# Row-maximum stage of attention on the Vector engine: a fused masked add-and-max for the second query chunk, a constant mask tile, and smaller block and output rings

A Trainium2 kernel in raw Bass, reviewed for correctness before it was run.

## The reference

~~~python
import numpy as np
import jax
import jax.numpy as jnp
def _softmax(x, axis=-1):
    return jax.nn.softmax(x, axis=axis)
def _gelu(x):
    return jax.nn.gelu(x, approximate=True)
def _silu(x):
    return jax.nn.silu(x)
def _sigmoid(x):
    return jax.nn.sigmoid(x)
def _layernorm(x, axis=-1, eps=1e-05):
    m = jnp.mean(x, axis=axis, keepdims=True)
    v = jnp.var(x, axis=axis, keepdims=True)
    return (x - m) / jnp.sqrt(v + eps)
def _scatter_add(tgt, idx, src, axis=0):
    return tgt.at[idx].add(src)
def _segment_sum(src, seg, n):
    return jax.ops.segment_sum(src, seg, n)
kernel_name = 'mk_seq_preln_d1_jaxref_r4_bb7288'
def setup_inputs(seed: int=0):
    np.random.seed(seed)
    _w = jnp.asarray
    def _L0_attn_setup():
        import jax, jax.numpy as jnp
        import numpy as np
        import math
        IN_DIM = 256
        LATENT_DIM = 64
        OUT_DIM = 256
        def _kaiming(key, fan_out, fan_in):
            std = math.sqrt(2.0 / fan_in)
            return jax.random.normal(key, (fan_out, fan_in), dtype=jnp.float32) * std
        key = jax.random.key(seed)
        kx, kt, kp, kg = jax.random.split(key, 4)
        x = jax.random.normal(kx, (8, 1024, IN_DIM), dtype=jnp.float32)
        W_theta = _kaiming(kt, LATENT_DIM, IN_DIM)
        W_phi = _kaiming(kp, LATENT_DIM, IN_DIM)
        W_g = _kaiming(kg, OUT_DIM, IN_DIM)
        return {'x': x, 'W_theta': W_theta, 'W_phi': W_phi, 'W_g': W_g}
    _L0_attn_in = _L0_attn_setup()
    def _L0_ffn_setup():
        import jax, jax.numpy as jnp
        import numpy as np
        HID = 256
        NH = 16
        NKV = 4
        HD = HID // NH
        E = 8
        TOPK = 2
        FFN = 512
        EPS = 1e-05
        THETA = 10000.0
        def _rmsnorm(x, w):
            var = jnp.mean(x * x, axis=-1, keepdims=True)
            return x * jax.lax.rsqrt(var + EPS) * w
        def _rope_tables(S):
            inv_freq = 1.0 / THETA ** (jnp.arange(0, HD, 2, dtype=jnp.float32) / HD)
            freqs = jnp.arange(S, dtype=jnp.float32)[:, None] * inv_freq[None, :]
            emb = jnp.concatenate([freqs, freqs], axis=-1)
            return (jnp.cos(emb), jnp.sin(emb))
        def _apply_rope(t, cos, sin):
            t1, t2 = jnp.split(t, 2, axis=-1)
            rot = jnp.concatenate([-t2, t1], axis=-1)
            return t * cos[None, :, None, :] + rot * sin[None, :, None, :]
        key = jax.random.key(seed)
        ks = jax.random.split(key, 6)
        B, S = (1, 512)
        x = jax.random.normal(ks[0], (B, S, HID), dtype=jnp.float32)
        wqkv = jax.random.normal(ks[1], ((NH + 2 * NKV) * HD, HID), dtype=jnp.float32) * 0.02
        wo = jax.random.normal(ks[2], (HID, NH * HD), dtype=jnp.float32) * 0.02
        gate_w = jax.random.normal(ks[3], (E, HID), dtype=jnp.float32) * 0.02
        w13 = jax.random.normal(ks[4], (E, 2 * FFN, HID), dtype=jnp.float32) * 0.02
        w2 = jax.random.normal(ks[5], (E, HID, FFN), dtype=jnp.float32) * 0.02
        return {'x': x, 'ln1_w': jnp.ones((HID,), jnp.float32), 'ln2_w': jnp.ones((HID,), jnp.float32), 'wqkv': wqkv, 'wo': wo, 'gate_w': gate_w, 'w13': w13, 'w2': w2}
    _L0_ffn_in = _L0_ffn_setup()
    _d = {'L0_attn_x': _L0_attn_in['x'], 'L0_attn_W_theta': _L0_attn_in['W_theta'], 'L0_attn_W_phi': _L0_attn_in['W_phi'], 'L0_attn_W_g': _L0_attn_in['W_g'], 'L0_ffn_ln1_w': _L0_ffn_in['ln1_w'], 'L0_ffn_ln2_w': _L0_ffn_in['ln2_w'], 'L0_ffn_wqkv': _L0_ffn_in['wqkv'], 'L0_ffn_wo': _L0_ffn_in['wo'], 'L0_ffn_gate_w': _L0_ffn_in['gate_w'], 'L0_ffn_w13': _L0_ffn_in['w13'], 'L0_ffn_w2': _L0_ffn_in['w2']}
    _x0 = _d['L0_attn_x']
    _d['L0_attn_x'] = jax.random.normal(jax.random.fold_in(jax.random.key(seed), 1), (4, 1024, 256), dtype=_x0.dtype)
    del _x0
    return _d
def reference(L0_attn_x, L0_attn_W_theta, L0_attn_W_phi, L0_attn_W_g, L0_ffn_ln1_w, L0_ffn_ln2_w, L0_ffn_wqkv, L0_ffn_wo, L0_ffn_gate_w, L0_ffn_w13, L0_ffn_w2):
    def _L0_attn_ref(x, W_theta, W_phi, W_g):
        import jax, jax.numpy as jnp
        import numpy as np
        import math
        IN_DIM = 256
        LATENT_DIM = 64
        OUT_DIM = 256
        def _kaiming(key, fan_out, fan_in):
            std = math.sqrt(2.0 / fan_in)
            return jax.random.normal(key, (fan_out, fan_in), dtype=jnp.float32) * std
        theta_x = jnp.einsum('bnf,lf->bnl', x, W_theta)
        phi_x = jnp.einsum('bnf,lf->bnl', x, W_phi)
        fun_g_x = jnp.einsum('bnf,of->bno', x, W_g)
        scale = 1.0 / math.sqrt(IN_DIM)
        att = jnp.einsum('bnl,bml->bnm', theta_x, phi_x) * scale
        return jnp.einsum('bnm,bmo->bno', att, fun_g_x)
    def _L0_ffn_ref(x, ln1_w, ln2_w, wqkv, wo, gate_w, w13, w2):
        import jax, jax.numpy as jnp
        import numpy as np
        HID = 256
        NH = 16
        NKV = 4
        HD = HID // NH
        E = 8
        TOPK = 2
        FFN = 512
        EPS = 1e-05
        THETA = 10000.0
        def _rmsnorm(x, w):
            var = jnp.mean(x * x, axis=-1, keepdims=True)
            return x * jax.lax.rsqrt(var + EPS) * w
        def _rope_tables(S):
            inv_freq = 1.0 / THETA ** (jnp.arange(0, HD, 2, dtype=jnp.float32) / HD)
            freqs = jnp.arange(S, dtype=jnp.float32)[:, None] * inv_freq[None, :]
            emb = jnp.concatenate([freqs, freqs], axis=-1)
            return (jnp.cos(emb), jnp.sin(emb))
        def _apply_rope(t, cos, sin):
            t1, t2 = jnp.split(t, 2, axis=-1)
            rot = jnp.concatenate([-t2, t1], axis=-1)
            return t * cos[None, :, None, :] + rot * sin[None, :, None, :]
        B, S, _ = x.shape
        h = _rmsnorm(x, ln1_w)
        qkv = jnp.einsum('bsh,oh->bso', h, wqkv)
        q = qkv[..., :NH * HD].reshape(B, S, NH, HD)
        k = qkv[..., NH * HD:(NH + NKV) * HD].reshape(B, S, NKV, HD)
        v = qkv[..., (NH + NKV) * HD:].reshape(B, S, NKV, HD)
        cos, sin = _rope_tables(S)
        q = _apply_rope(q, cos, sin)
        k = _apply_rope(k, cos, sin)
        groups = NH // NKV
        k = jnp.repeat(k, groups, axis=2)
        v = jnp.repeat(v, groups, axis=2)
        scale = HD ** (-0.5)
        scores = jnp.einsum('bqhd,bkhd->bhqk', q, k) * scale
        causal = jnp.tril(jnp.ones((S, S), dtype=bool))
        scores = jnp.where(causal[None, None], scores, jnp.finfo(scores.dtype).min)
        probs = jax.nn.softmax(scores, axis=-1)
        attn = jnp.einsum('bhqk,bkhd->bqhd', probs, v).reshape(B, S, NH * HD)
        x = x + jnp.einsum('bso,ho->bsh', attn, wo)
        h = _rmsnorm(x, ln2_w).reshape(-1, HID)
        T = h.shape[0]
        logits = jnp.einsum('th,eh->te', h, gate_w)
        rprobs = jax.nn.softmax(logits.astype(jnp.float32), axis=-1)
        topw, topi = jax.lax.top_k(rprobs, TOPK)
        topw = topw / jnp.sum(topw, axis=-1, keepdims=True)
        wfull = jnp.zeros((T, E), jnp.float32).at[jnp.arange(T)[:, None], topi].set(topw)
        wfull = wfull.astype(h.dtype)
        out = jnp.zeros((T, HID), h.dtype)
        for e in range(E):
            w1 = w13[e, :FFN]
            w3 = w13[e, FFN:]
            g = jax.nn.silu(h @ w1.T) * (h @ w3.T)
            out = out + jnp.einsum('tf,hf->th', g, w2[e]) * wfull[:, e:e + 1]
        return x + out.reshape(B, S, HID)
    x = L0_attn_x
    x = x + _L0_attn_ref(_layernorm(x, axis=-1), L0_attn_W_theta, L0_attn_W_phi, L0_attn_W_g)
    x = x + _L0_ffn_ref(_layernorm(x, axis=-1), L0_ffn_ln1_w, L0_ffn_ln2_w, L0_ffn_wqkv, L0_ffn_wo, L0_ffn_gate_w, L0_ffn_w13, L0_ffn_w2)
    return x
_drawn_inputs = setup_inputs
def setup_inputs(seed=0):
    import zlib
    import numpy as np
    out = dict(_drawn_inputs(seed))
    spreads = {'L0_ffn_ln1_w': (1.0, 0.6), 'L0_ffn_ln2_w': (1.0, 0.6)}
    factors = {'L0_ffn_wqkv': 8.0,
     'L0_ffn_wo': 8.0,
     'L0_ffn_gate_w': 8.0,
     'L0_ffn_w13': 8.0,
     'L0_ffn_w2': 8.0}
    for name, (base, spread) in spreads.items():
        noise = np.random.default_rng([zlib.crc32(name.encode()), seed]).standard_normal(out[name].shape)
        drawn = base * np.exp(spread * noise) if base else spread * noise
        out[name] = jnp.asarray(drawn.astype(out[name].dtype))
    for name, factor in factors.items():
        out[name] = (out[name] * factor).astype(out[name].dtype)
    return out
~~~

## The kernel before

This version passed the check below.

Parts that the change does not touch are left out, as marked.

~~~python
from collections import deque
from contextlib import ExitStack
import numpy as np
import concourse.bass as bass
from concourse import mybir
F32 = mybir.dt.float32
BF16 = mybir.dt.bfloat16
I32 = mybir.dt.int32
U32 = mybir.dt.uint32
ALU = mybir.AluOpType
ACT = mybir.ActivationFunctionType
AX = mybir.AxisListType
P = 128
NBATCH, SEQ, D = 4, 1024, 256
KD = D // P
TPB = SEQ // P
NTILE = NBATCH * TPB
LATENT = 64
NH, NKV, HD = 16, 4, 16
GRP = NH // NKV
QK = (NH + NKV) * HD
QKV = (NH + 2 * NKV) * HD
NE, TOPK, FFN = 8, 2, 512
KF = FFN // P
EPS = 1e-5
CH = 512
QR = SEQ // CH
TPR = CH // P
THETA = 10000.0
HK = NKV * HD // 2
KPARTS = (3, 2, 1)
STACK = sum(KPARTS) * HD
NMAX = 2
NPACK = 1 + GRP
MASKED = -1e38
NSTACK = 3
GROUPS = ((0,), (1,), (2,), (3,))
RW = D + 2
NOWHERE = 1 << 20
PAD_BLOCKS = 4
NBLK, NYOUT, NLABEL = 4, 3, 8
NSLOT, NGATED = 4, 4
LAST = len(GROUPS) - 1
def split_rows():
    blocks, left = [], [0]
    for gi, g in enumerate(GROUPS):
        n = left[-1] + TOPK * len(g) * SEQ
        blocks.append((n + NE * (P - 1)) // P if gi == LAST else -(-(n - NE * (P - 1)) // P))
        left.append(n - blocks[-1] * P)
    return blocks, left[:-1]
NB, LEFT = split_rows()
NLEFT = max(LEFT) // P
assert all(n in (0, NLEFT * P) for n in LEFT)
MOST = 16
assert all(LEFT[gi] + len(g) * SEQ <= MOST * P for gi, g in enumerate(GROUPS))
WORK = [(gi, c) for gi in range(len(GROUPS)) for c in range(NB[gi])]
STAGED = sum(NB[:2])
HEAD_GROUPS = [(b, g) for b in range(NBATCH) for g in range(NKV)]
def max_units(r):
    if r:
        return [(jj, hh, 1, CH, (jj + 1) * P) for jj in range(TPR) for hh in range(GRP)]
    units = []
    for jj in range(TPR):
        w = (jj + 1) * P
        nh = GRP if jj < 2 else 2
        units += [(jj, h0, nh, w if jj < 2 else CH, w) for h0 in range(0, GRP, nh)]
    return units
def max_banks(r, u):
    return 1 if not r and max_units(r)[u][0] == 0 else 2
def heads_in(r, kt):
    n = min(GRP, CH // (CH - max(kt * P - r * CH, 0)))
    return n, range(0, GRP, n)
KEYS = ((0, 1, 2, 3), (4, 0, 5, 1, 6, 2, 7, 3))
def all_scored(b, g, r, kt):
    return ("score", b, g, r, kt, heads_in(r, kt)[1][-1])
RSQRT_STEPS = 11
NORM1_STEPS, NORM2_STEPS, NORM3_STEPS = RSQRT_STEPS + 2, RSQRT_STEPS + 3, RSQRT_STEPS + 1
PROJECT_DUE = ((-900, -800), (-2, 24), (8, 36), (20, 48))
# ... lines 79 to 84 left out
LATENCY = 0.15
LANDING = {"load_x": 6.0, "x1_store": 5.0, "x1_load": 6.0, "split_store": 3.2, "stack": 3.5, "maxT": 2.0, "pack": 3.0, "recip_store": 3.5, "spread": 8.0, "base_store": 4.0,
           "fill": 6.0, "carry": 7.0, "w13": 8.0, "w2": 8.0, "scatter": 4.5, "fetch": 5.0, "down": 3.5}
WORK_OF = {
# ... lines 89 to 101 left out
def work_of(step):
# ... lines 103 to 121 left out
    if stage == "up":
        took = 1.75 if at[0] < STAGED else 1.85
        return (("PE", took), ("DVE", 0.72)) if at[1] else (("PE", took), ("ACT", 0.62), ("DVE", 0.72))
    return WORK_OF[stage]
ENGINES = ("PE", "DVE", "ACT", "POOL", "SP")
RING = 7
IN_RING = ("pair", "xnT", "gram", "square", "x1", "hT", "v", "k_mm", "q1_mm", "q2_mm", "max", "maxT", "score", "wo", "h2T", "gate", "rank",
           "blockT", "up", "gatedT", "down")
WARM, WINDOW, WARM_TOOK, WARM_FROM = 0.8, 3.4, 0.22, 12.0
AHEAD = {"DVE": 1.7, "ACT": 1.9}
def plan():
# ... lines 133 to 139 left out
    NEVER = 1e9
# ... lines 141 to 303 left out
    FILLS = [("fill", i) for i in range(-(-NB[LAST] // PAD_BLOCKS))]
# ... lines 305 to 307 left out
    KTS = sum((r + 1) * TPR for r in range(QR))
    WHOLE = NKV * KTS
# ... lines 310 to 366 left out
    LATER = 1e5
    END = NBATCH * WHOLE
# ... lines 369 to 403 left out
    def ready_at(step):
        ready = 0.0
        for s in needs(step):
            if s not in done:
                return None
            ready = max(ready, done[s] + LATENCY)
        return ready
    def keep_warm(until):
        while True:
# ... lines 413 to 427 left out
            worked.append((at, clock["PE"]))
    heads = [next(s, None) for s in streams]
    known = [None] * len(streams)
    progress, now = -1000.0, 0.0
    while any(heads) or any(q for e in ENGINES for q in pending[e].values()):
        best = None
        picks = {}
        for engine in ENGINES:
            free = max(clock[engine], now)
            for queue in pending[engine].values():
                if queue:
# ... lines 439 to 443 left out
                    if engine not in picks or key < picks[engine][0]:
                        picks[engine] = key, start, None, due, step, i
        for n, head in enumerate(heads):
            if head is None:
                continue
            due, step = head
            if lazy[n] and due > progress:
                continue
            if known[n] is None:
                if len(step) > 1 and count.get(step[0], 0) < per_batch.get(step[0], 0) * step[1]:
                    continue
                known[n] = ready_at(step)
                if known[n] is None:
                    continue
            chain = work_of(step)
# ... lines 459 to 472 left out
        for engine, pick in picks.items():
            if best is None or pick[1] < best[1][1]:
                best = engine, pick
        engine, (_, start, n, due, step, i) = best
# ... lines 477 to 485 left out
        if i == 0:
            steps.append(step)
            count[step[0]] = count.get(step[0], 0) + 1
            heads[n], known[n] = next(streams[n], None), None
            if in_ring and not (step[0] == "gram" and step[2]):
                place[step] = seat(step)
# ... lines 492 to 522 left out
def mega_kernel(nc, x, wtheta, wphi, wgT, ln1, ln2, wqkvT, woT, gateT, w13T, w2T,
                rope_q, rope_k, eye, tri, ids, out):
    with ExitStack() as ctx:
# ... lines 526 to 529 left out
        def sb(name, shape, dt=F32):
            return ctx.enter_context(nc.sbuf_tensor(name, shape, dt))[:]
# ... lines 532 to 544 left out
        xn, xnT = [grid(v, TPB) for v in sets[0:2]], [grid(v, KD) for v in sets[2:4]]
        h, hT = xn, xnT
        gram, gw, mix = grid(gram_f, KD), grid(gw_f, KD), grid(mix_f, KD)
        splits = [s.rearrange("p (s q) -> p s q", s=3) for s in (
            split_f.bitcast(BF16)[:, 0:3 * CH], split_f.bitcast(BF16)[:, 3 * CH:6 * CH])]
        (wgT_f, pair_f, wqkv_f, x_even, x_odd, rot3, rot4, qk32_1, qres_1) = carve(
            w2_mem, [KD * D, KD * D, KD * QKV, TPB * D, TPB * D, CH, CH, CH, CH])
        qk32, qres = (qk32_0, qk32_1), (qres_0, qres_1)
        rots = [(rot1, rot2), (rot3, rot4)]
        cosK, sinK = cosK[0:2 * HK], cosK[2 * HK:4 * HK]
        wgT_s, pairT, wqkv_s = grid(wgT_f, KD), grid(pair_f, KD), grid(wqkv_f, KD)
        x1 = [grid(x_even, TPB), grid(x_odd, TPB)]
        x1_late = sb("x1_late", [P, TPB * D]).rearrange("p (t c) -> p t c", t=TPB)
        v1 = sb("v1", [P, NBATCH * TPB * NKV * (HD + 1)]).rearrange("p (b t g c) -> p b t g c", b=NBATCH, t=TPB, g=NKV)
        w13_s = w13_mem.rearrange("p (k n) -> p k n", k=KD)
        stack_n = (GRP + 1) * SEQ
        stack_mem = sb("stack_mem", [P, NSTACK * stack_n // 2])
        stack = [stack_mem.bitcast(BF16)[:, i * stack_n:(i + 1) * stack_n].rearrange("p (r h t) -> p r h t", r=QR, h=GRP + 1)
                 for i in range(NSTACK)]
        probs_mem = sb("probs_mem", [P, 2 * GRP * CH])
        probs = [p.rearrange("p (h q) -> p h q", h=GRP) for p in (probs_mem[:, 0:GRP * CH], probs_mem[:, GRP * CH:])]
        hrow = sb("hrow", [P, TPB * RW]).rearrange("p (t c) -> p t c", t=TPB)
        attnT = sb("attnT", [P, KD * SEQ]).rearrange("p (k t) -> p k t", k=KD)
        heads_out = [sb("heads_out0", [P, CH]), sb("heads_out1", [P, CH])]
        recip_rows = sb("recip_rows", [P, SEQ])
        sums = sb("sums", [P, 2 * GRP * SEQ // P])
        wo_s = sb("wo_s", [P, KD * D]).rearrange("p (k n) -> p k n", k=KD)
        gate_s = sb("gate_s", [P, KD * NE]).rearrange("p (k n) -> p k n", k=KD)
        ln1_s = sb("ln1_s", [P, KD])
        ln2_s = sb("ln2_s", [P, KD])
        ident = sb("ident", [P, P])
        identb = sb("identb", [P, P], BF16)
        causal = sb("causal", [P, P], BF16)
        before = sb("before", [P, P], BF16)
        onesb = sb("onesb", [P, P], BF16)
        st = sb("st", [P, 2 * TPB * 6]).rearrange("p (s t c) -> p s t c", s=2, t=TPB)
        mv = sb("mv", [P, 2 * TPB * 2]).rearrange("p (s t c) -> p s t c", s=2, t=TPB)
        sumsq = sb("sumsq", [P, TPB])
        squares = sb("squares", [P, D], BF16)
        rt = sb("rt", [P, 3 * 6 * TPB]).rearrange("p (s a t) -> p s a t", s=3, a=6)
        scales, shifts = (sb(n, [P, NBATCH * 2 * TPB]).rearrange("p (b a t) -> p b a t", b=NBATCH, a=2) for n in ("scales", "shifts"))
        rstd2 = sb("rstd2", [P, TPB])
        mx = sb("mx", [P, 2 * 16]).rearrange("p (c n) -> p c n", c=2)
        mneg_parts = sb("mneg_parts", [16, NMAX * P], BF16).rearrange("p (s q) -> p s q", s=NMAX)
        h2T = sb("h2T", [P, KD * 2 * P]).rearrange("p (k t) -> p k t", k=KD)
        logits = sb("logits", [P, 2 * TPB * NE]).rearrange("p (t e) -> p t e", t=2 * TPB)
        ids_s = sb("ids_s", [P, NTILE], I32)
        iota = sb("iota", [P, 32])
        iota128 = sb("iota128", [P, MOST + 1])
        onesf = sb("onesf", [P, NE])
        falling = sb("falling", [P, NE])
        resets = sb("resets", [P, NE * TPB])
        bexp_mem = sb("bexp", [1, sum(NB)], I32)
        bexp = [bexp_mem[:, sum(NB[:i]):sum(NB[:i + 1])] for i in range(len(GROUPS))]
        tri_in = recip_rows[:, 0:2 * P]
        left_rows = sb("left_rows", [P, NLEFT * RW]).rearrange("p (t c) -> p t c", t=NLEFT)
        pad = left_rows[:, 0]
        iota_left = sb("iota_left", [P, NLEFT])
        left_of = sb("left_of", [P, LAST * 3 * NE]).rearrange("p (g a e) -> p g a e", g=LAST, a=3)
        wt_f, wp_f = sets[1][0:LATENT, 0:D], sets[1][0:LATENT, D:2 * D]
        blocks = [sb(f"block{i}", [P, RW]) for i in range(NBLK)]
        blockT = [grid(sb(f"blockT{i}", [P, KD * P]), KD) for i in range(2)]
        gated = [sb(f"gated{i}", [P, FFN]) for i in range(2)]
        gatedT = [sb(f"gatedT{i}", [P, FFN]) for i in range(2)]
        def gated_of(w):
            return gated[w % 2] if w < STAGED else (gated + gatedT)[w % NGATED]
        youts = [sb(f"yout{i}", [P, D]) for i in range(NYOUT)]
        slots = [grid(m[:, i * KD * 2 * FFN:(i + 1) * KD * 2 * FFN], KD) for m in (probs_mem, stack_mem) for i in range(2)]
        assert len(slots) == NSLOT
        labels = sb("labels", [P, NLABEL * 2])
        labels = [labels[:, 2 * i:2 * i + 2] for i in range(NLABEL)]
        n8 = TPB * NE
        route_sizes = [n8, n8, n8, n8, n8, 4 * TPB, 2 * TPB, 11 * NE, MOST * NE, NLEFT + 1, max(NB) + 1]
# ... lines 618 to 626 left out
        psum = ctx.enter_context(nc.psum_tensor("psum", [P, 8 * CH], F32))[:]
# ... lines 628 to 630 left out
        emptied = {
# ... lines 632 to 637 left out
            "up": lambda s: ("gated", nth[s]), "gatedT": lambda s: ("gatedT_out", nth[s]), "down": lambda s: ("y", nth[s])}
        turn, free = {}, {}
        for step in steps:
            if step in place:
                at, n = place[step]
                turn[step] = psum[:, at * CH:(at + n) * CH], [free[i] for i in range(at, at + n) if i in free]
                if step[0] != "warm":
                    for i in range(at, at + n):
                        free[i] = emptied[step[0]](step)
        recips = nc.dram_tensor("recips", [NBATCH * KD, 2 * QR, GRP, CH], F32, kind="Internal").ap()
        parts = [nc.dram_tensor(f"qk_parts{b}", [3, QR, QK, CH], BF16, kind="Internal").ap() for b in range(NBATCH)]
        rows = [nc.dram_tensor(f"routed{i}", [n * P + (LEFT + [0])[i + 1], RW], F32, kind="Internal").ap() for i, n in enumerate(NB)]
# ... lines 650 to 669 left out
        sem = {n: ctx.enter_context(nc.semaphore(n)) for n in names}
# ... lines 671 to 695 left out
        def _(e):
# ... lines 697 to 712 left out
            for dst, src in ((cosT, rope_q[0]), (sinT, rope_q[1]), (cosK, rope_k[0]), (sinK, rope_k[1])):
                e.dma_start(dst, src).then_inc(sem["load_rope"], 16)
            e.dma_start(tri_in.rearrange("p (a b) -> p a b", a=2), tri).then_inc(sem["load_tri"], 16)
            e.dma_start(ids_s, ids).then_inc(sem["load_ids"], 16)
            e.dma_start(ln2_s, ln2.rearrange("(k p) -> p k", p=P), allow_slow_non_contiguous=True).then_inc(sem["load_ln2"], 16)
# ... lines 718 to 727 left out
            for step in orders["SP"]:
# ... lines 729 to 752 left out
                elif stage == "stack":
# ... lines 754 to 757 left out
                    if n >= NSTACK:
                        stack_read(q, *HEAD_GROUPS[n - NSTACK])
                    e.dma_start(s[to:to + nk * HD, c, GRP, :], parts[b][0:nk, c, NH * HD + g:QK:NKV, :].rearrange("s i t -> i s t")).then_inc(landing, 16)
                    e.dma_start(s[to:to + nk * HD, c, 0:GRP, :].rearrange("p h t -> p (h t)"),
                                q_rows(b, qp, c)[g].unsqueeze(1).broadcast_to([HD, nk, GRP * CH])).then_inc(landing, 16)
# ... lines 763 to 806 left out
                elif stage == "fill":
# ... lines 808 to 811 left out
                    q.wait_ge("set", 2)
                    e.dma_start(to, pad.unsqueeze(1).broadcast_to([P, to.shape[1], RW])).then_inc(sem[f"pad_store{m % 2}"], 16)
                elif stage == "carry":
                    gi, = at
# ... lines 816 to 830 left out
                elif stage == "fetch":
# ... lines 832 to 836 left out
                    if w >= NBLK:
                        q.wait_ge("blockT_mm", w - NBLK + 1)
                        q.wait_ge("label", w - NBLK + 1)
                    e.dma_start(blocks[w % NBLK], rows[gi][c * P:(c + 1) * P, :]).then_inc(sem[f"block_load{w % 6}"], 16)
            q.wait_ge("add_out", 16 * len(WORK))
            landed(q, "base_store", 4, NTILE)
        @block.gpsimd
        def _(e):
# ... lines 845 to 876 left out
            for step in orders["POOL"]:
# ... lines 878 to 914 left out
                elif stage == "scatter":
# ... lines 916 to 929 left out
                    e.indirect_dma_start(rows[gi], bass.IndirectOffsetOnAxis(ap=places(gi)[0][s].bitcast(I32)[:, c:c + 1], axis=0),
                                         source, None).then_inc(sem[f"scatter{m % 6}"], 16)
                elif stage == "label":
                    w, = at
                    q.wait_ge(*slot("block_load", 6, w))
                    q.wait_ge("add_out", 16 * (w - NLABEL + 1))
                    q.wait_ge("y", w - NLABEL + 1)
                    e.tensor_copy(labels[w % NLABEL].bitcast(I32), blocks[w % NBLK].bitcast(I32)[:, D:D + 2]).then_inc(sem["label"], 1)
                elif stage == "down":
                    w, = at
# ... lines 940 to 948 left out
        def _(e):
            q = Queue(e, sem)
            for step in orders["ACT"]:
                stage, *at = step
                if stage == "pair":
                    q.wait_ge("pair_mm", 1)
                    e.activation(pairT, grid(turn[step][0], KD), ACT.Copy, scale=float(D) ** -0.5).then_inc(sem["pair_out"], 1)
                elif stage == "xn":
                    b, j = at
# ... lines 958 to 996 left out
                elif stage == "xnT":
                    b, c = at
                    q.wait_ge("xnT_mm", nth[step])
                    if b > 1:
                        q.wait_ge("v_mm", b - 1)
                        q.wait_ge("q2_mm", QR * (b - 1))
                    e.activation(xnT[b % 2][:, :, 2 * c * P:(2 * c + 2) * P], grid(turn[step][0], KD), ACT.Copy).then_inc(sem["xnT_out"], 1)
                elif stage == "gram" and at[1] == KD - 1:
                    q.wait_ge("gram_mm", nth[step])
                    e.activation(gram, grid(turn["gram", at[0], 0][0], KD), ACT.Copy).then_inc(sem["gram_out"], 1)
                elif stage == "square":
                    q.wait_ge("square_mm", nth[step])
                    e.activation((gw, mix)[at[1]], grid(turn[step][0], KD), ACT.Copy).then_inc(sem["square_out"], 1)
                elif stage == "hT":
                    b, c = at
                    q.wait_ge("hT_mm", nth[step])
                    q.wait_ge("x1_mm", TPB // 2 * (b + 1))
                    e.activation(hT[b % 2][:, :, 2 * c * P:(2 * c + 2) * P], grid(turn[step][0], KD), ACT.Copy).then_inc(sem["hT_out"], 1)
                elif stage == "v":
                    b, = at
# ... lines 1017 to 1030 left out
                elif stage == "score":
# ... lines 1032 to 1034 left out
                    q.wait_ge("pv_mm", m - 1)
                    e.activation(probs[m % 2][:, hh:hh + n, q0:CH], grid(turn[step][0][:, 0:n * (CH - q0)], n), ACT.Exp, scale=float(HD) ** -0.5).then_inc(sem["exp"], 1)
                elif stage == "pv":
                    b, g, r, kt = at
# ... lines 1039 to 1043 left out
                elif stage == "h2T":
                    q.wait_ge("h2T_mm", nth[step])
                    q.wait_ge("gate_mm", nth[step] - 1)
                    e.activation(h2T, grid(turn[step][0], KD), ACT.Copy).then_inc(sem["h2T_out"], 1)
                elif stage == "wexp":
                    gi, = at
# ... lines 1050 to 1052 left out
                elif stage == "up" and at[1] == 0:
# ... lines 1054 to 1059 left out
                    else:
                        q.wait_ge("gatedT_mm" if w % NGATED < 2 else "down_mm", STAGED - (w % 2 == STAGED % 2))
                    e.activation(gated_of(w), turn[step][0], ACT.Tanh, scale=0.5).then_inc(sem["tanh"], 1)
                elif stage == "gatedT":
                    w, = at
                    q.wait_ge("gatedT_mm", w + 1)
                    q.wait_ge("down_mm", w - 1)
                    e.activation(gatedT[w % 2], turn[step][0], ACT.Copy).then_inc(sem["gatedT_out"], 1)
                elif stage == "stage_even":
                    w, = at
# ... lines 1070 to 1078 left out
        def _(e):
# ... lines 1080 to 1084 left out
            def rsqrt(name, dst, a, u, w):
                ai, ui, di = a.bitcast(I32), u.bitcast(I32), dst.bitcast(I32)
                in_chain(name)
                e.tensor_scalar(ui, ai, 1, None, ALU.logical_shift_right).then_inc(sem[name], 1)
                yield
                in_chain(name)
# ... lines 1091 to 1102 left out
            def norm1(b):
# ... lines 1104 to 1106 left out
                in_chain("norm1")
                e.tensor_scalar(s[:, 1], m[:, :, 1], EPS, None, ALU.add).then_inc(sem["norm1"], 1)
                yield
                yield from rsqrt("norm1", s[:, 0], s[:, 1], s[:, 2], s[:, 3])
# ... lines 1111 to 1113 left out
            def norm2(b):
# ... lines 1115 to 1118 left out
                in_chain("norm2")
                e.tensor_scalar(s[:, 0], m[:, :, 1], EPS, None, ALU.add).then_inc(sem["norm2"], 1)
                yield
                in_chain("norm2")
# ... lines 1123 to 1137 left out
            def route(gi):
# ... lines 1139 to 1155 left out
                for ev, lv, qv, at in ((e1v, l1, q1, lg), (e2v, l2, q2, runv)):
                    if at is runv:
                        in_chain(n)
                        e.scalar_tensor_tensor(runv, e1v, MASKED, lg, ALU.mult, ALU.add).then_inc(sem[n], 1)
                        yield
                    in_chain(n)
                    e.tensor_reduce(lv, at, AX.X, ALU.max).then_inc(sem[n], 1)
                    yield
                    in_chain(n)
# ... lines 1165 to 1169 left out
                    in_chain(n)
                    e.tensor_reduce(qv, ev, AX.X, ALU.max).then_inc(sem[n], 1)
                    yield
                    in_chain(n)
# ... lines 1174 to 1222 left out
                in_chain(n)
                e.tensor_reduce(nblk, jmv, AX.X, ALU.add).then_inc(sem[n], 1)
                yield
                in_chain(n)
# ... lines 1227 to 1231 left out
                if gi == LAST:
                    in_chain(n)
                    e.tensor_scalar(begin, startb, float(P), None, ALU.mult).then_inc(sem[n], 1)
                    yield
                    in_chain(n)
                    e.tensor_tensor(posv, posv, by_expert(begin), ALU.add).then_inc(sem[n], 1)
                    yield
                else:
# ... lines 1240 to 1246 left out
                    in_chain(n)
                    e.tensor_scalar(taken, taken, float(P), None, ALU.mult).then_inc(sem[n], 1)
                    yield
                    in_chain(n)
                    e.tensor_scalar(begin, startb, float(P), None, ALU.mult).then_inc(sem[n], 1)
                    yield
                    in_chain(n)
# ... lines 1254 to 1285 left out
                in_chain(n)
                e.tensor_reduce(q1, e1v, AX.X, ALU.add).then_inc(sem[n], 1)
                yield
                in_chain(n)
                e.tensor_reduce(q2, e2v, AX.X, ALU.add).then_inc(sem[n], 1)
                yield
                in_chain(n)
# ... lines 1293 to 1297 left out
                if gi:
# ... lines 1299 to 1334 left out
                        e.tensor_tensor(m1, m1, m3, ALU.add).then_inc(sem[n], 1)
                        yield
                    moved = jm[:, 0:NLEFT]
                    in_chain(n)
                    e.tensor_reduce(moved, m1, AX.X, ALU.add).then_inc(sem[n], 1)
                    yield
                    in_chain(n)
                    e.tensor_tensor(moved, moved, iota_left, ALU.add).then_inc(sem[n], 1)
                    yield
                    in_chain(n)
                    e.tensor_copy(lpos[:, 0:NLEFT].bitcast(I32), moved).then_inc(sem[n], 1)
                    yield
                acc, ended = blk[0:1, 0:nb], grid(route_mem[0:1, 0:nb * (NE - 1)], nb)
                in_chain(n)
                e.tensor_tensor(ended, iota[0:1, 0:nb].unsqueeze(2).broadcast_to([1, nb, NE - 1]), endb[0:1, 0:NE - 1].unsqueeze(1).broadcast_to([1, nb, NE - 1]), ALU.is_ge
                                ).then_inc(sem[n], 1)
                yield
                in_chain(n)
                e.tensor_reduce(acc, ended, AX.X, ALU.add).then_inc(sem[n], 1)
                yield
                in_chain(n)
                e.tensor_scalar(bexp[gi], acc, float(2 * FFN), None, ALU.mult).then_inc(sem[n], 1)
                yield
            chains = {}
            def go_on(make, *key):
                if (make, key) not in chains:
                    chains[make, key] = make(*key)
                next(chains[make, key])
            for step in orders["DVE"]:
                stage, *at = step
                if stage == "prepare":
                    q.wait_ge("load_eye", 16)
                    e.tensor_copy(identb, ident).then_inc(sem["const"], 1)
                    q.wait_ge("load_tri", 16)
                    e.tensor_scalar(causal, tri_in[:, 0:P], MASKED, None, ALU.mult).then_inc(sem["const"], 1)
                    e.tensor_copy(before, tri_in[:, P:2 * P]).then_inc(sem["const"], 1)
                    e.memset(onesb, 1.0).then_inc(sem["const"], 1)
                    e.memset(pv_bank, 0.0).then_inc(sem["const"], 1)
                    q.wait_ge("load_wqkv", 32)
                    for k in range(KD):
                        e.tensor_scalar(wqkv_s[:, k], wqkv_s[:, k], ln1_s[:, k:k + 1], None, ALU.mult).then_inc(sem["wqkv"], 1)
                    q.wait_ge("load_ln2", 16)
                    q.wait_ge("load_gate", 16)
                    for k in range(KD):
                        e.tensor_scalar(gate_s[:, k], gate_s[:, k], ln2_s[:, k:k + 1], None, ALU.mult).then_inc(sem["gate_w"], 1)
                elif stage == "stats":
                    b, j = at
                    q.wait_ge(f"x_half{j // (TPB // 2)}", 16 * (b + 1))
                    q.wait_ge("aggr2", TPB * (b - 1))
                    e.bn_stats(st[:, b % 2, j], x1[b % 2][:, j]).then_inc(sem["stats"], 1)
                elif stage == "aggr":
                    b, j = at
                    q.wait_ge("stats", TPB * (b + 1))
                    q.wait_ge("norm2", NORM2_STEPS * (b - 1))
                    e.bn_aggr(mv[:, b % 2, j], st[:, b % 2, j]).then_inc(sem["aggr"], 1)
                elif stage == "norm1":
                    go_on(norm1, at[0])
                elif stage == "x1":
                    b, i = at
                    to = x1[b % 2][:, 2 * i:2 * i + 2]
                    q.wait_ge("x1_mm", nth[step])
                    q.wait_ge("xn", TPB * (b + 1))
                    e.tensor_tensor(to, grid(turn[step][0], 2), to, ALU.add).then_inc(sem["x1"], 1)
                elif stage == "stats2":
                    b, j = at
                    q.wait_ge("x1", nth["x1", b, j // 2])
                    q.wait_ge("aggr", TPB * (b + 1))
# ... lines 1402 to 1409 left out
                elif stage == "k_mm":
                    b, c = at
                    cols, n, bk = slice(c * CH, (c + 1) * CH), split_unit(b, c, 0), turn[step][0]
                    lo, hi = slice(0, HK), slice(HK, 2 * HK)
                    q.wait_ge("k_mm", nth[step])
# ... lines 1415 to 1418 left out
                    e.tensor_tensor(rot2[hi], bk[lo, :], sinK[hi, cols], ALU.mult).then_inc(sem["rope"], 1)
                elif stage == "q2_mm":
                    b, c = at
                    cols, n = slice(c * CH, (c + 1) * CH), split_unit(b, c, 0)
                    first, second = turn["q1_mm", b, c][0], turn[step][0]
                    q.wait_ge("q1_mm", nth[step])
                    q.wait_ge("q2_mm", nth[step])
                    q.wait_ge("split_sum", n - 1)
                    e.tensor_tensor(rot3, first, cosT[:, cols], ALU.mult).then_inc(sem["rope"], 1)
                    e.tensor_tensor(rot4, second, sinT[:, cols], ALU.mult).then_inc(sem["rope"], 1)
                    q.wait_ge("split_sum", n + 1)
                    e.tensor_tensor(rot1, second, cosT[:, cols], ALU.mult).then_inc(sem["rope"], 1)
                    e.tensor_tensor(rot2, first, sinT[:, cols], ALU.mult).then_inc(sem["rope"], 1)
                elif stage == "split" and at[0] == 0 and at[3] in (0, 4):
                    b, c, u, i = at
                    m, n = split_unit(b, c, u), (2 * HK, P, P)[u]
                    r1, r2 = rots[u == 1]
                    sp3 = splits[m % 2]
                    if i == 0:
                        q.wait_ge("rope", 7 * (b * QR + c) + (3, 5, 7)[u])
                        q.wait_ge("split_res", m - 1)
                        e.tensor_tensor(qk32[m % 2][0:n], r1[0:n], r2[0:n], (ALU.add, ALU.subtract, ALU.add)[u]).then_inc(sem["split_sum"], 1)
                    else:
                        q.wait_ge("split_mid", m + 1)
                        e.tensor_tensor(sp3[0:n, 2], qres[m % 2][0:n], sp3[0:n, 1], ALU.subtract).then_inc(sem["split_lo"], 1)
                elif stage == "max":
                    b, g, r, u = at
                    jj, h0, nh, pitch, w = max_units(r)[u]
                    to = mx[:, r, :].rearrange("p (h j) -> p h j", h=GRP)[:, h0:h0 + nh, jj]
                    took = turn[step][0]
                    took = took[:, 0:CH + w].unsqueeze(1) if r else took[:, 0:nh * pitch].rearrange("p (h k) -> p h k", h=nh)[:, :, 0:w]
                    q.wait_ge("max_mm", nth[step])
                    q.wait_ge("maxT_mm", chunk(b, g, r) - 1)
                    e.tensor_reduce(to, took, AX.X, ALU.max).then_inc(sem["max"], 1)
                elif stage == "maxT":
                    b, g, r = at
                    m, bk = chunk(b, g, r), turn[step][0]
                    q.wait_ge("maxT_mm", m + 1)
                    if m:
                        q.wait_ge(*slot("max_load", 2, m - 1, NMAX))
                    e.tensor_scalar(mneg_parts[:, 0], bk[0:16, 0:P], -1.0, None, ALU.mult).then_inc(sem["neg"], 1)
                    q.wait_ge("neg", 2 * m + 1)
                    e.scalar_tensor_tensor(mneg_parts[:, 1], bk[0:16, 0:P], -1.0, mneg_parts[:, 0], ALU.mult, ALU.subtract).then_inc(sem["neg"], 1)
                elif stage == "recip":
                    b, k = at
                    for m in range(chunk(b, 2 * k + 1, 0), chunk(b, 2 * k + 1, 0) + QR):
                        q.wait_ge(*slot("pack", 2, m, NPACK))
                    e.reciprocal(sums, sums).then_inc(sem["recip"], 1)
                elif stage == "wo":
                    b, j = at
                    t = b * TPB + j
                    hr = hrow[:, j, 0:D]
                    q.wait_ge("wo_mm", nth[step])
                    q.wait_ge("xhat", t + 1)
                    e.tensor_tensor(hr, turn[step][0][:, 0:D], hr, ALU.add).then_inc(sem["x2"], 1)
                elif stage == "norm3":
                    go_on(norm3, at[0])
                elif stage == "gate":
                    b, c = at
                    q.wait_ge("gate_mm", nth[step])
                    if b > 1:
                        q.wait_ge("route", routed(b - 2, "hot"))
                    e.tensor_copy(logits[:, b % 2 * TPB + 2 * c:b % 2 * TPB + 2 * c + 2], grid(turn[step][0][:, 0:2 * NE], 2)).then_inc(sem["logits"], 1)
                elif stage == "route":
                    go_on(route, at[0])
                elif stage == "rank":
                    gi, = at
                    bk, n8 = turn[step][0], len(GROUPS[gi]) * TPB * NE
                    q.wait_ge("rank_mm", gi + 1)
                    q.wait_ge("route", routed(gi, "hot"))
# ... lines 1489 to 1497 left out
                elif stage == "blockT":
                    w, = at
                    q.wait_ge("blockT_mm", w + 1)
                    q.wait_ge("up_mm", 2 * (w - 1))
                    e.tensor_copy(blockT[w % 2], grid(turn[step][0][:, 0:KD * P], KD)).then_inc(sem["blockT_out"], 1)
                elif stage == "up":
                    w, half = at
                    if half == 0:
                        q.wait_ge("tanh", w + 1)
                        q.wait_ge("up_mm", nth[step])
                        e.scalar_tensor_tensor(gated_of(w), gated_of(w), 1.0, turn[step][0], ALU.add, ALU.mult).then_inc(sem["gated"], 1)
                    else:
                        q.wait_ge("up_mm", nth[step])
                        q.wait_ge("gated", 2 * w + 1)
                        e.tensor_tensor(gated_of(w), turn[step][0], gated_of(w), ALU.mult).then_inc(sem["gated"], 1)
                elif stage == "down":
                    w, = at
                    q.wait_ge("down_mm", w + 1)
                    q.wait_ge("add_out", 16 * (w - NYOUT + 1))
                    q.wait_ge("label", w + 1)
                    e.tensor_scalar(youts[w % NYOUT], turn[step][0][:, 0:D], labels[w % NLABEL][:, 1:2], None, ALU.mult).then_inc(sem["y"], 1)
                elif stage == "stage_odd":
                    w, = at
# ... lines 1521 to 1529 left out
        def _(e):
            q = Queue(e, sem)
            offset = {}
            for step in orders["PE"]:
                stage, *at = step
                if step in turn:
                    bk, emptied_at = turn[step]
                    for signal in emptied_at:
                        q.wait_ge(*signal)
# ... lines 1539 to 1554 left out
                elif stage == "gram":
                    b, k = at
                    bk = turn["gram", b, 0][0]
                    q.wait_ge("xn", TPB * (b + 1))
                    for j in range(TPB):
# ... lines 1560 to 1607 left out
                elif stage == "max":
# ... lines 1609 to 1615 left out
                    for c in range(nh):
                        rows_of = s[0:STACK, r, h0 + c, jj * P:(jj + 1) * P]
                        if r:
                            e.matmul(bk[:, 0:CH], rows_of, s[0:STACK, 0, GRP, :], start=True, stop=True)
                        to = bk[:, CH:CH + w] if r else bk[:, c * pitch:c * pitch + w]
                        if w == P and not r:
                            m = e.matmul(to, rows_of, s[0:STACK, r, GRP, 0:w], start=False, stop=c == nh - 1)
                        else:
                            e.matmul(to, rows_of, s[0:STACK, r, GRP, 0:w], start=True, stop=False)
                            m = e.matmul(to[:, w - P:w], identb, causal, start=False, stop=True)
                    m.then_inc(sem["max_mm"], 1)
                elif stage == "maxT":
# ... lines 1628 to 1730 left out
def kernel(L0_attn_x, L0_attn_W_theta, L0_attn_W_phi, L0_attn_W_g, L0_ffn_ln1_w, L0_ffn_ln2_w,
# ... lines 1732 to 1751 left out
    args = [nc.dram_tensor(k, v.shape, mybir.dt.from_np(v.dtype), kind="ExternalInput").ap() for k, v in ins.items()]
    out = nc.dram_tensor("out_0", [NBATCH, SEQ, D], F32, kind="ExternalOutput").ap()
# ... lines 1754 to 1757 left out
~~~

## The change

The row maximum of the second query chunk (`r == 1`) is to be taken by one `tensor_tensor_reduce`. It adds a causal mask to the scores in PSUM and reduces by max in the same pass, so that masking can move from the Tensor engine to the Vector engine. A bf16 tile `wide` holds zeros followed by the scaled triangle, and a slice of it ending at the last column lines the triangle up with the diagonal block for each `jj`. `NBLK` and `NYOUT` each drop by one to pay for the new tile in SBUF.

~~~diff
--- before.py
+++ after.py
@@ -37,9 +37,9 @@
 GROUPS = ((0,), (1,), (2,), (3,))
 RW = D + 2
 NOWHERE = 1 << 20
 PAD_BLOCKS = 4
-NBLK, NYOUT, NLABEL = 4, 3, 8
+NBLK, NYOUT, NLABEL = 3, 2, 8
 NSLOT, NGATED = 4, 4
 LAST = len(GROUPS) - 1
 def split_rows():
     blocks, left = [], [0]
@@ -574,8 +574,10 @@
         ln2_s = sb("ln2_s", [P, KD])
         ident = sb("ident", [P, P])
         identb = sb("identb", [P, P], BF16)
         causal = sb("causal", [P, P], BF16)
+        wide = sb("wide", [P, 2 * CH], BF16)
+        junk = sb("junk", [P, 1], BF16)
         before = sb("before", [P, P], BF16)
         onesb = sb("onesb", [P, P], BF16)
         st = sb("st", [P, 2 * TPB * 6]).rearrange("p (s t c) -> p s t c", s=2, t=TPB)
         mv = sb("mv", [P, 2 * TPB * 2]).rearrange("p (s t c) -> p s t c", s=2, t=TPB)
@@ -1364,8 +1366,10 @@
                 stage, *at = step
                 if stage == "prepare":
                     q.wait_ge("load_eye", 16)
                     e.tensor_copy(identb, ident).then_inc(sem["const"], 1)
+                    e.memset(wide, 0.0)
+                    e.tensor_scalar(wide[:, 2 * CH - P:2 * CH], tri_in[:, 0:P], MASKED, None, ALU.mult)
                     q.wait_ge("load_tri", 16)
                     e.tensor_scalar(causal, tri_in[:, 0:P], MASKED, None, ALU.mult).then_inc(sem["const"], 1)
                     e.tensor_copy(before, tri_in[:, P:2 * P]).then_inc(sem["const"], 1)
                     e.memset(onesb, 1.0).then_inc(sem["const"], 1)
@@ -1448,9 +1452,12 @@
                     took = turn[step][0]
                     took = took[:, 0:CH + w].unsqueeze(1) if r else took[:, 0:nh * pitch].rearrange("p (h k) -> p h k", h=nh)[:, :, 0:w]
                     q.wait_ge("max_mm", nth[step])
                     q.wait_ge("maxT_mm", chunk(b, g, r) - 1)
-                    e.tensor_reduce(to, took, AX.X, ALU.max).then_inc(sem["max"], 1)
+                    if r:
+                        e.tensor_tensor_reduce(turn[step][0][:, 0:CH + w], turn[step][0][:, 0:CH + w], wide[:, CH - w:2 * CH], 1.0, -3e38, ALU.add, ALU.max, to).then_inc(sem["max"], 1)
+                    else:
+                        e.tensor_reduce(to, took, AX.X, ALU.max).then_inc(sem["max"], 1)
                 elif stage == "maxT":
                     b, g, r = at
                     m, bk = chunk(b, g, r), turn[step][0]
                     q.wait_ge("maxT_mm", m + 1)
~~~

## The check

The check is the build for the chip, then a run in the instruction-level simulator with its race detector on. The run must end, and the outputs must be finite and agree with the reference within bounds. The ways it can end:

A. it passes
B. a data race: two accesses to the same memory (SBUF, PSUM or DRAM) that nothing orders, a PSUM bank conflict among them
C. a semaphore race: a wait that different increments can meet, or an increment or clear that is not ordered with a wait and can change what the wait sees
D. deadlock or hang: instructions wait on each other for ever, whether the build finds the cycle, the simulator stops, or the run times out
E. NaN or inf turns up in an output or on the way
F. wrong values: finite, but they differ from the reference by more than the check allows
G. a read of memory that was never written or still holds another tile's data, or an access out of bounds
H. the build refuses the kernel: no space, an operand or instruction that the hardware rules do not allow, or a check of the builder such as low-precision accumulation
I. the chip stops the program with an error

## The review, before the run

**Building `wide` in `prepare` (least trust).** The new lines stand between two waits:

`q.wait_ge("load_eye", 16)`
`e.tensor_copy(identb, ident).then_inc(sem["const"], 1)`
`e.memset(wide, 0.0)`
`e.tensor_scalar(wide[:, 2 * CH - P:2 * CH], tri_in[:, 0:P], MASKED, None, ALU.mult)`
`q.wait_ge("load_tri", 16)`

`tri_in` is `recip_rows[:, 0:2 * P]`. It is written by the SP DMA `e.dma_start(tri_in..., tri).then_inc(sem["load_tri"], 16)`, issued after the four rope loads. The new `tensor_scalar` reads those bytes before the Vector engine waits on `load_tri`.

The only wait ahead of it is `load_eye`, which is another DMA's semaphore. Even on one queue, the Trainium skill's DMA page says completion is not FIFO per issuing engine. Nothing orders this read with that write. The old `causal` line reads the same source correctly, one line below the wait.

If the read comes first in simulated time, it is a read of never-written bytes. If the DMA is already in flight, it is a plain read/write race. In that second case the missing order would be reported.

**Same-engine order on `wide`.** The `memset` covers all 1024 columns and the `tensor_scalar` rewrites columns 896 to 1023. Neither carries a `then_inc`, and no wait separates them. This file orders dependent Vector instructions explicitly, as in `in_chain(n)` and `q.wait_ge("neg", 2 * m + 1)`. This overlapping pair of writes is therefore a second unordered pair, in the same two lines. The later readers in `max` come after many self-waits of the Vector engine, so they are less doubtful.

**The fused reduce.**
- Slice: for `r == 1`, `w = (jj+1)*128`. `wide[:, CH-w:2*CH]` has `CH + w` columns, equal to the PSUM slice, and the triangle falls on the last 128. Correct.
- Shape: `max_units(1)` has `nh = 1`, so `to` is `[P, 1]`, which suits an accumulator output.
- PSUM: one PSUM input and one SBUF input, so the limit of one PSUM tensor input holds. The output is fp32 in place, a 4-byte write. The `CH + w` columns lie in the unit's two banks, as before.
- Order: `max_mm` is waited before the read, and `max` is still incremented once per unit. The bank-release count is unchanged, and the in-place write finishes before PE reuses the banks.
- Numerics: PE still adds `causal`, so masked entries get about -2e38, finite in fp32 and above the -3e38 seed. Unmasked entries get +0. Redundant but harmless.
- The call's argument order and its acceptance by the builder cannot be checked from the text. That is the main chance of H.

**SBUF space.** `wide` takes 2048 bytes per partition and `junk` 2. Dropping one `block` (258 × 4 = 1032) and one `yout` (1024) frees 2056. It fits. `junk` is never used.

**`NBLK = 3`.** `fetch` waits `blockT_mm` and `label` at `w - NBLK + 1 = w - 2`, meaning block `w-3` has been consumed by both readers. Index `w % NBLK` is used in both `fetch` and `label`. The six `block_load` semaphores exceed three in-flight blocks. Safe.

**`NYOUT = 2`.** `down` waits `add_out` at `16 * (w - 1)`, which means add `w-2` is done before `youts[w % 2]` is rewritten. This is the right count if the adds into `out` are serialised, as accumulating DMAs need; the Pool lines that would show it are omitted. `NLABEL` is unchanged.

**Deadlock.** The engine orders come from `plan()`. The omitted dependency table should use the same `NBLK`, in which case the tighter ring of blocks only delays steps here. No cycle is visible.

**Conclusion.** The read of `tri_in` ahead of its wait cannot be closed by any line. With the race detector on, an unordered access is the likeliest first report. An uninitialised read or a NaN is the alternative if that check fires sooner.

A 3%, B 64%, C 2%, D 2%, E 10%, F 2%, G 10%, H 6%, I 1%

Forecast: B.

## The result

The version failed with a data race.

~~~text
RaceCondition: Single-core race (core 0)
WRITE(wide) without proper synchronization with prior op WRITE(wide) which is DVE instruction #44, but this WRITE is only synchronized with DVE instructions through #37.
Prior Instruction I-5880 : DVE Memset out=[dt.uint32@wide_set:[[512, 128], [1, 512]]] mode=Const constant=0 
Current Instruction I-5881 : DVE TensorScalarPtr out=[dt.bfloat16@wide_set+896:[[1024, 128], [1, 128]]] in=[dt.float32@recip_rows_set:[[1024, 128], [1, 128]], -100000000000000000000000000000000000000] op0=AluOpType.mult reverse0=False op1=AluOpType.bypass reverse1=False apply_transpose=False is_tensor_scalar_addr=False is_scalar_tensor_tensor=False is_tensor_tensor_scan=False negate_second_output=False 
~~~

## The repair

A later version passed the same check. Against the failing version:

~~~diff
--- before.py
+++ after.py
@@ -1361,19 +1361,19 @@
             def go_on(make, *key):
                 if (make, key) not in chains:
                     chains[make, key] = make(*key)
                 next(chains[make, key])
             for step in orders["DVE"]:
                 stage, *at = step
                 if stage == "prepare":
                     q.wait_ge("load_eye", 16)
                     e.tensor_copy(identb, ident).then_inc(sem["const"], 1)
-                    e.memset(wide, 0.0)
+                    e.memset(wide[:, 0:2 * CH - P], 0.0)
                     e.tensor_scalar(wide[:, 2 * CH - P:2 * CH], tri_in[:, 0:P], MASKED, None, ALU.mult)
                     q.wait_ge("load_tri", 16)
                     e.tensor_scalar(causal, tri_in[:, 0:P], MASKED, None, ALU.mult).then_inc(sem["const"], 1)
                     e.tensor_copy(before, tri_in[:, P:2 * P]).then_inc(sem["const"], 1)
                     e.memset(onesb, 1.0).then_inc(sem["const"], 1)
                     e.memset(pv_bank, 0.0).then_inc(sem["const"], 1)
                     q.wait_ge("load_wqkv", 32)
                     for k in range(KD):
                         e.tensor_scalar(wqkv_s[:, k], wqkv_s[:, k], ln1_s[:, k:k + 1], None, ALU.mult).then_inc(sem["wqkv"], 1)
~~~

## Why

The fault lies in two adjacent lines of `prepare` on the Vector engine:

`e.memset(wide, 0.0)`
`e.tensor_scalar(wide[:, 2 * CH - P:2 * CH], tri_in[:, 0:P], MASKED, None, ALU.mult)`

`wide` is `[P, 2 * CH]` in bf16, which is 1024 columns. The memset writes all of them. The tool prints it as uint32 with 512 words per partition, which is the same 2048 bytes. The `tensor_scalar` then writes columns 896 to 1023. In the memset's words these are 448 to 511, so the last 128 columns are written twice.

The memset carries no `then_inc`, and no wait stands between the two lines. Program order on one engine is not accepted as order here. The message says the second write "is only synchronized with DVE instructions through #37", while the memset is #44. The wait shown just before, `q.wait_ge("load_eye", 16)`, is on a DMA semaphore and says nothing about the memset. The two writes are therefore an unordered write-after-write pair. The tool stops at the second of them, I-5881.

The repair changes one line, to `e.memset(wide[:, 0:2 * CH - P], 0.0)`. The memset now covers columns 0 to 895 and the `tensor_scalar` covers 896 to 1023. The regions meet at byte 1792, which is a whole number of 4-byte words, and share nothing. This cures the conflict, because there is no longer a pair of writes whose order matters. Nothing in the repair silences the checker. It adds no semaphore: neither write to `wide` has a `then_inc`, yet the readers in `max` passed. That fits a checker in which waiting for a later Vector instruction covers the earlier ones, as "through #37" suggests.

The repair leaves the rest of the change alone: the fused `tensor_tensor_reduce`, `NBLK, NYOUT, NLABEL = 3, 2, 8`, the unused `junk` tile and the second mask addition. The passing run shows that none of these fails the check.

It also leaves the `tensor_scalar` that reads `tri_in` ahead of `q.wait_ge("load_tri", 16)`. That version passed, so this read was not what failed, and the check accepted it. Why is not settled. One possibility is that steps placed earlier in `orders["DVE"]` had already waited on something that covers the load. Another is that the check takes the `load_eye` transfer as covering it; the place where that DMA is issued is left out. Moving the line below the `load_tri` wait would make the order explicit (not run).

## On a chip

Nothing shown measures two overlapping Vector writes with no wait between them; the VectorE page of the Trainium skill measures stale same-engine reads after writes and says the pipeline flush does not make those safe. By the code, values would survive either order here: PE still adds `causal` for `r == 1`, so a zero left in the triangle part of `wide` would still leave masked scores near -1e38. The practical harm of this pair is therefore doubtful, and the objection shown is the checker's. The read of `tri_in` is another matter: why the check accepted it is not settled, so the passing run does not show that read to be safe on a chip.

## The review in hindsight

The letter was right, and the pair the tool named was found: "The `memset` covers all 1024 columns and the `tensor_scalar` rewrites columns 896 to 1023. Neither carries a `then_inc`, and no wait separates them." Comparing that with the file's habit of explicit waits, `in_chain(n)` and `q.wait_ge("neg", 2 * m + 1)`, was the sound step.

The ranking was wrong for this check. The review put the `tri_in` read first, wrote "Nothing orders this read with that write", and rested its conclusion on that read alone. The repaired version keeps the read before the `load_tri` wait and passes.

The unchecked assumption was "The only wait ahead of it is `load_eye`". It takes the text of the `prepare` branch for the whole of the engine's history. The loop `for step in orders["DVE"]` shows that other steps can come first, with waits of their own, and the issue point of the `load_eye` DMA was not in view. The read deserved to be called doubtful. The overlapping writes stand next to each other in the printed lines with nothing between them, and should have led.

## What to carry to other kernels

When a tile is initialised by a full memset and then partly overwritten, check that something orders the two writes, even on one engine: this race detector did not take program order as enough. Where the regions can be made disjoint, shrinking the memset removes that pair without a semaphore; a later reader still has to be ordered after both writes. When judging a missing wait in a scheduled kernel, separate pairs that the printed lines decide from those that depend on what the engine waited for earlier.
